# A change to a kernel

A Trainium2 kernel in raw Bass. Each change is traced through the code before it is run; then its result is given, and at the end why.

## The inputs

From the reference program:

~~~python
kernel_name = 'mk_dlrm_tower_d1_rec_r8_636a32'
~~~

The reference program's inputs, by name, type and shape:

~~~text
dense_ctx: float32 [512, 16]
ids: int32 [512, 27]
tbl_0: float32 [1250, 128]
tbl_1: float32 [12500, 128]
tbl_2: float32 [125000, 128]
tbl_3: float32 [1000, 128]
tbl_4: float32 [1000, 128]
tbl_5: float32 [1250, 128]
tbl_6: float32 [1250, 128]
tbl_7: float32 [1000, 128]
tbl_8: float32 [1000, 128]
tbl_9: float32 [1250, 128]
tbl_10: float32 [1250, 128]
tbl_11: float32 [12500, 128]
tbl_12: float32 [1000, 128]
tbl_13: float32 [1000, 128]
tbl_14: float32 [12500, 128]
tbl_15: float32 [12500, 128]
tbl_16: float32 [1000, 128]
tbl_17: float32 [1250, 128]
tbl_18: float32 [1250, 128]
tbl_19: float32 [1000, 128]
tbl_20: float32 [1000, 128]
tbl_21: float32 [1250, 128]
tbl_22: float32 [12500, 128]
tbl_23: float32 [1250, 128]
tbl_24: float32 [12500, 128]
tbl_25: float32 [1250, 128]
tbl_26: float32 [1000, 128]
W_top1: float32 [367, 512]
b_top1: float32 [512]
W_top2: float32 [512, 256]
b_top2: float32 [256]
W_top3: float32 [256, 1]
~~~

## The kernel

This version passes the check below. Parts that the changes do not touch are left out, as marked.

~~~python
from contextlib import ExitStack
import concourse.bass as bass
from concourse import mybir
F32 = mybir.dt.float32
F32R = mybir.dt.float32r
I32 = mybir.dt.int32
U32 = mybir.dt.uint32
ALU = mybir.AluOpType
ACT = mybir.ActivationFunctionType
P = 128
QUAD = 32
QUADS = P // QUAD
BANK = 512
TGROUP = 4
EXACT_ROWS = 4096
ROWBUFS = 24
WARMUP = 5
WARM_AGAIN = 5
TABLEBUFS = 4
HOTBUFS = 16
HIGHS_FIRST = 4
HOTS_FIRST = 2
BOTH_FIRST = 3
LOW_PIECE = 4
# ... lines 25 to 47 stand in the diff
    DROWS, B = dense.shape[1:]
    D = gathered[0].shape[1]
    H1 = w1.shape[2]
    H2 = w2.shape[2]
    OB1, OB2 = H1 // P, H2 // P
    PR = 125
# ... lines 54 to 56 left out
    FIRST = [sum(WIDTH[:p]) for p in range(NSETS)]
    PER_ROW = [picked[FIRST[p]].shape[0] // PR for p in range(NSETS)]
    HOT = [sum(PER_ROW[:p]) for p in range(NSETS + 1)]
    MOST = max(PER_ROW)
    SET_OF = [p for p in range(NSETS) for _ in range(WIDTH[p])]
    BLOCKS = P // QUADS
    REGION = 16
    REGIONS = BLOCKS // REGION
    assert D == P and B == CHUNKS * P == BANK and F <= QUAD - DROWS and OB1 == 4 and OB2 == 2
    assert HOT[WHOLE] % HOTBUFS == MOST and WHOLE % 2 == 1 and min(WIDTH[WHOLE:]) == PAIR
    assert min(PER_ROW) == MOST and MOST % LOW_PIECE == 0 and max(WIDTH) <= PAIR and HOT[NSETS] - HOT[WHOLE] == HOTBUFS == 2 * MOST and HALVED == 2
    assert all(picked[i].shape[0] == PR * PER_ROW[SET_OF[i]] <= EXACT_ROWS for i in range(K))
    LOW = low_columns(F)
    MOVED = moved_row(1, F)
# ... lines 71 to 93 stand in the diff
        def ps(name, shape):
            return ctx.enter_context(nc.psum_tensor(name, shape, F32))
        def sem(name):
            return ctx.enter_context(nc.semaphore(name))
        idx = sb("idx", [P, CHUNKS, F - K], I32)
        rows = sb("rows", [P, ROWBUFS, D])
        with ExitStack() as loading:
            ids_int = sb("ids_int", [P, B], I32, within=loading)
        embT = sb("embT", [P, B, QUAD])
        pairs = sb("pairs", [P, CHUNKS, TILES, P])
        ident = sb("ident", [P, P])
# ... lines 105 to 107 left out
        with ExitStack() as picking:
            table = sb("table", [PR, TABLEBUFS, MOST, D], within=picking)
            ids_f = sb("ids_f", [P, B], F32R, within=picking)
            chooser = sb("chooser", [P, K], F32R, within=picking)
            rownum = sb("rownum", [PR, MOST], within=picking)
            wanted = sb("wanted", [PR, 2, PAIR, B], within=picking)
            high = sb("high", [PR, 2, PAIR, MOST, D], F32R, within=picking)
            low = sb("low", [PR, 2, PAIR, MOST, D], F32R, within=picking)
            onehot = sb("onehot", [PR, HOTBUFS, PAIR, B], F32R, within=picking)
        w1_sb = sb("w1_sb", [P, TILES, H1])
        w2_sb = sb("w2_sb", [P, OB1, H2])
        stage = sb("stage", [LOW, 2, LOW, P])
        h1 = sb("h1", [P, 2, OB1, P])
        h2 = sb("h2", [P, 2, OB2, P])
        y_sb = sb("y_sb", [1, B])
        acc = ps("acc", [P, 4, BANK])
        wide = ps("wide", [P, 2, BANK])
        tp = ps("tp", [P, 2, TGROUP, P])
        s_ids = sem("s_ids")
# ... lines 127 to 129 left out
        s_w2 = sem("s_w2")
        s_small = sem("s_small")
        s_dense = sem("s_dense")
# ... lines 133 to 142 stand in the diff
        s_spreadfirst = sem("s_spreadfirst")
        s_wanted = sem("s_wanted")
        s_wantedsecond = sem("s_wantedsecond")
# ... lines 146 to 149 left out
        s_used = sem("s_used")
        s_half = sem("s_half")
        s_pickout = sem("s_pickout")
# ... lines 153 to 164 stand in the diff
        s_h2 = sem("s_h2")
        s_h2out = [sem(f"s_h2out{i}") for i in range(2)]
        s_yacc = sem("s_yacc")
        s_yout = sem("s_yout")
        def h1_order(c):
            return (0, 1, 2, 3) if c % 2 == 0 else (2, 3, 0, 1)
        def h1_bank(c, o):
            return tp[:, o, 0, :] if c == LASTC and o < 2 else acc[:, o, 0:P]
        def h2_bank(c, o):
            return h1_bank(c, h1_order(c)[o])
        def y_bank(c):
            return h2_bank(c, 0)[0:1]
        def h1_done(c, o):
            return c * OB1 + h1_order(c).index(o) + 1
        def h1_left(c, o):
            return 2 * c + h1_order(c).index(o) // 2 + 1
        def moved_count(c):
            return 16 * MOVES * (c // 2 + 1)
# ... lines 183 to 186 left out
        def products(h, columns):
            return wide[:, h, 0:REGION * columns].rearrange("p (g n) -> p g n", g=REGION)
        def sample(c, s, g):
            return c * P + s * BLOCKS + g
        def of_sample(c, s, g, a, b):
# ... lines 192 to 218 stand in the diff
            return copy(stage[:, c % 2, :, b0:b0 + REGION],
# ... lines 220 to 243 stand in the diff
        def _(sp):
            def load_table(i):
                if i >= TABLEBUFS:
                    sp.wait_ge(s_low, i - TABLEBUFS + 1)
                k = PER_ROW[SET_OF[i]]
                rows_of = picked[i].rearrange("(p k) d -> p k d", k=k)
                cut = PR // 16 * 16
                for a, b in ((0, cut), (cut, PR)):
                    sp.dma_start(table[a:b, i % TABLEBUFS, 0:k, :], rows_of[a:b]).then_inc(s_table[i % TABLEBUFS], 16)
            sp.dma_start(idx[:, :, :], ids).then_inc(s_ids, 16)
            sp.wait_ge(s_idszero, 1)
            sp.dma_start(ids_int[0:K, :], ids_picked).then_inc(s_idsp, 16)
            for i in range(K):
                load_table(i)
            sp.dma_start(w3_sb[:, :], w3).then_inc(s_small, 16)
            sp.dma_start(b1_sb[:, :], b1).then_inc(s_small, 16)
            sp.dma_start(b2_sb[:, :], b2).then_inc(s_small, 16)
            sp.wait_ge(s_cleared, 1)
            for r in range(TILES):
                sp.dma_start(pairs[P - DROWS:P, :, r, :],
                             dense[r].rearrange("d (c b) -> d c b", c=CHUNKS)).then_inc(s_dense, 16)
            sp.wait_ge(s_low, K)
            sp.dma_start(w1_sb[:, :, :], w1).then_inc(s_w1, 16)
            sp.dma_start(w2_sb[:, :, :], w2).then_inc(s_w2, 16)
            def move(c):
                for j, (first, last) in enumerate(MOVED_SETS):
                    at = QUAD * j + moved_row(j, F)
                    sp.dma_start(pairs[at:at + last, c, 0:last - first + 1, :],
                                 stage[0:last, c % 2, first - 1:last, :]).then_inc(s_moved[c % 2], 16)
# ... lines 273 to 275 left out
            for c in range(CHUNKS):
                for e in range(2):
                    if c < STAGED:
                        sp.wait_ge(s_pairs[e], REGIONS * (c + 1))
                    else:
                        sp.wait_ge(s_stage[e], c - STAGED + 1)
                        if c < LASTC:
                            sp.wait_ge(s_pairs[e], REGIONS * c + 1)
                move(c)
            for c in range(CHUNKS):
                store_y(c)
            sp.wait_ge(s_y, 16 * CHUNKS)
        @block.gpsimd
        def _(pool):
            nc.gpsimd.iota(rownum[:, :], base=0, pattern=[[1, MOST]], channel_multiplier=MOST,
                           allow_small_or_imprecise_dtypes=True).then_inc(s_rownum, 1)
            nc.gpsimd.memset(ident[:, :], 0.0).then_inc(s_zeroident, 1)
            pool.wait_ge(s_zeroident, 1)
            nc.gpsimd.affine_select(out=ident[:, :], in_=ident[:, :], compare_op=ALU.not_equal, fill=1.0,
# ... lines 295 to 301 stand in the diff
                            pool.wait_ge(s_tp, groups_before(n - ROWBUFS))
                        pool.indirect_dma_start(
# ... lines 304 to 309 stand in the diff
                if p >= 1:
                    pe.wait_ge(s_wanted, p)
                if p == 1:
                    pe.wait_ge(s_wantedsecond, 1)
                for t in range(WIDTH[p]):
                    last = nc.tensor.matmul(wide[:, t, :], chooser[:, FIRST[p] + t:FIRST[p] + t + 1].to_broadcast([P, P]), ids_f[:, :],
# ... lines 316 to 319 left out
            def pick(p):
                def times(part, t, k, start, stop):
                    return nc.tensor.matmul(acc[:, pick_bank(p, t), :], part[:, p % 2, t, k, :],
# ... lines 323 to 325 left out
                first = HIGHS_FIRST if p == 0 else 1
                for t in range(WIDTH[p]):
                    pe.wait_ge(s_high, FIRST[p] + t + 1)
                    for k in range(first):
# ... lines 330 to 340 left out
                for k in range(first, PER_ROW[p]):
# ... lines 342 to 344 left out
                    for t in range(WIDTH[p]):
                        times(high, t, k, False, False)
                        last = times(low, t, k, False, k == PER_ROW[p] - 1)
                    last.then_inc(s_used, 1)
            def pick_half(p, half, k0, k1):
                cols = slice(half * (B // 2), (half + 1) * (B // 2))
# ... lines 351 to 357 left out
                for k in range(k0, k1):
# ... lines 359 to 362 left out
                    for t in range(WIDTH[p]):
                        for part in (high, low):
                            last = nc.tensor.matmul(acc[:, pick_bank(p, t), cols], part[:, p % 2, t, k, :],
                                                    onehot[:, (HOT[p] + k) % HOTBUFS, t, cols],
                                                    start=(k == 0 and part is high),
                                                    stop=(k == PER_ROW[p] - 1 and part is low))
# ... lines 369 to 395 stand in the diff
                        pe.wait_ge(s_emb[bank], (groups + 1 - bank) // 2)
                    if n >= 2:
                        for e in range(2):
                            pe.wait_ge(s_pairs[e], n - 1)
                for g in range(part * (REGION // 2), (part + 1) * (REGION // 2)):
                    for s in range(QUADS):
                        last = nc.tensor.matmul(products(h, columns)[QUAD * s:QUAD * s + columns, g, :],
                                                of_sample(c, s, h * REGION + g, 0, columns),
# ... lines 404 to 422 stand in the diff
                                            start=(r == 0), stop=(r == TILES - 1))
                if r == TILES - 1:
                    last.then_inc(s_h1, 1)
            def bank_free(c, o):
                if c == 0:
                    pe.wait_ge(s_halfout, 2 * HALVED)
# ... lines 429 to 435 stand in the diff
                    pe.wait_ge(s_h2out[1], c)
                else:
                    pe.wait_ge(s_h1out[o % 2], h1_left(c - 1, o))
            def layer1(c, blocks):
                pe.wait_ge(s_moved[c % 2], moved_count(c))
                if c == STAGED:
                    for e in range(2):
                        pe.wait_ge(s_pairs[e], REGIONS * (c + 1))
# ... lines 444 to 449 stand in the diff
                    i = order[n]
                    pe.wait_ge(s_h1out[i % 2], h1_left(c, i))
                    for o in range(OB2):
                        if n == 0 and o == 1:
                            pe.wait_ge(s_h1out[order[1] % 2], h1_left(c, order[1]))
# ... lines 455 to 458 left out
            def layer3(c):
                for i in range(OB2):
                    pe.wait_ge(s_h2out[i], c + 1)
                    last = nc.tensor.matmul(y_bank(c), w3_sb[:, i:i + 1], h2[:, c % 2, i, :],
                                            start=(i == 0), stop=(i == OB2 - 1))
                last.then_inc(s_yacc, 1)
            pe.wait_ge(s_ident, 1)
            for _ in range(WARMUP):
                nc.tensor.matmul(acc[:, 0, 0:P], ident[:, :], ident[:, :], start=True, stop=True)
# ... lines 468 to 470 left out
            for _ in range(WARM_AGAIN):
# ... lines 472 to 501 left out
            gram(1, 0, 0)
            pick_half(b, 1, 4, 6)
            gram(1, 0, 1)
            pick_half(b, 1, 6, MOST)
            gram(1, 1, 0)
            transposes(10)
            gram(1, 1, 1)
            pe.wait_ge(s_w1, 16)
            pe.wait_ge(s_small, 48)
            pe.wait_ge(s_dense, 16 * TILES)
            layer1(0, h1_order(0))
# ... lines 513 to 516 left out
            layer3(0)
            transposes(13)
            layer1(1, h1_order(1))
            transposes(14)
            layer2(1, (0, 1))
            gram(2, 0, 0)
            layer2(1, (2, 3))
# ... lines 524 to 559 stand in the diff
            def one_hot(p, k):
                n = HOT[p] + k
                if n >= HOTBUFS:
# ... lines 563 to 566 left out
            def both_hot(half, k, done):
                cols = slice(half * (B // 2), (half + 1) * (B // 2))
                return nc.vector.tensor_scalar(onehot[:, k:k + MOST + 1:MOST, :, cols], wanted[:, :, :, cols],
                                               rownum[:, k:k + 1], None, ALU.is_equal).then_inc(done, 1)
            def split_low(i):
# ... lines 572 to 576 left out
                for a in range(0, k, LOW_PIECE):
                    last = nc.vector.tensor_tensor(low[:, p % 2, t, a:a + LOW_PIECE, :],
                                                   table[:, i % TABLEBUFS, a:a + LOW_PIECE, :],
                                                   high[:, p % 2, t, a:a + LOW_PIECE, :].bitcast(F32), ALU.subtract)
                last.then_inc(s_low, 1)
            def transposed(n):
                dve.wait_ge(s_tp, n + 1)
                emb_out(nc.vector.tensor_copy, n).then_inc(s_emb[n % 2], 1)
            def gram_out(c, h):
                dve.wait_ge(s_gram, c * REGIONS + h + 1)
                if c >= 2 and h == 0:
                    dve.wait_ge(s_moved[c % 2], moved_count(c - 2))
                pairs_out(nc.vector.tensor_copy, c, h, (0, 1)).then_inc(s_pairs[0], 1)
# ... lines 590 to 614 stand in the diff
                        dve.wait_ge(s_h1, h1_done(c, o))
                        nc.vector.tensor_scalar(h1[:, c % 2, o, :], h1_bank(c, o), b1_sb[:, o:o + 1], 0.0,
                                                ALU.add, ALU.max).then_inc(s_h1out[0], 1)
            def h2_block(c):
                dve.wait_ge(s_h2, c * OB2 + 1)
                nc.vector.tensor_scalar(h2[:, c % 2, 0, :], h2_bank(c, 0), b2_sb[:, 0:1], 0.0,
                                        ALU.add, ALU.max).then_inc(s_h2out[0], 1)
            def y_row(c):
                dve.wait_ge(s_yacc, c + 1)
                nc.vector.tensor_copy(y_sb[0:1, c * P:(c + 1) * P], y_bank(c)).then_inc(s_yout, 1)
            nc.vector.memset(ids_int[:, :], 0).then_inc(s_idszero, 1)
            dve.wait_ge(s_ident, 1)
            nc.vector.tensor_copy(chooser[:, :], ident[:, 0:K]).then_inc(s_chooser, 1)
# ... lines 628 to 630 left out
            nc.vector.tensor_copy(wanted[:, 0, 1, :], wide[0:PR, 1, :]).then_inc(s_wantedsecond, 1)
# ... lines 632 to 648 left out
                        split_low(FIRST[WHOLE + 1] + t)
                dve.wait_ge(s_used, HOT[WHOLE - 1] + k + 1)
                both_hot(0, k, s_onehot)
# ... lines 652 to 657 stand in the diff
            dve.wait_ge(s_onehot_rest, MOST)
            gram_out(0, 0)
            transposed(9)
# ... lines 661 to 664 left out
            h1_blocks(0, h1_order(0))
            h2_block(0)
            transposed(12)
            y_row(0)
            h1_blocks(1, h1_order(1))
            transposed(14)
# ... lines 671 to 693 stand in the diff
            def split_high(i):
                p, t = SET_OF[i], i - FIRST[SET_OF[i]]
                k = PER_ROW[p]
# ... lines 697 to 699 left out
                nc.scalar.copy(high[:, p % 2, t, 0:k, :], table[:, i % TABLEBUFS, 0:k, :]).then_inc(s_high, 1)
            def wanted_out(p):
# ... lines 702 to 704 left out
                nc.scalar.copy(wanted[:, p % 2, 0:WIDTH[p], :], wide[0:PR, 0:WIDTH[p], :]).then_inc(s_wanted, 1)
            def picked_out(p):
                act.wait_ge(s_used, HOT[p + 1])
                bank = pick_bank(p, 0)
                nc.scalar.copy(embT[:, :, FIRST[p]:FIRST[p] + WIDTH[p]],
                               acc[:, bank:bank + WIDTH[p], :].rearrange("d t b -> d b t"),
                               ).then_inc(s_pickout, 1)
            def half_out(p, half):
                act.wait_ge(s_half, half_done(p, half))
                cols = slice(half * (B // 2), (half + 1) * (B // 2))
                bank = pick_bank(p, 0)
                nc.scalar.copy(embT[:, cols, FIRST[p]:FIRST[p] + WIDTH[p]],
                               acc[:, bank:bank + WIDTH[p], cols].rearrange("d t b -> d b t"),
                               ).then_inc(s_halfout, 1)
            def transposed(n):
                act.wait_ge(s_tp, n + 1)
                emb_out(nc.scalar.copy, n).then_inc(s_emb[n % 2], 1)
            def gram_out(c, h):
                act.wait_ge(s_gram, c * REGIONS + h + 1)
                if c >= 2 and h == 0:
                    act.wait_ge(s_moved[c % 2], moved_count(c - 2))
                pairs_out(nc.scalar.copy, c, h, (2, 3)).then_inc(s_pairs[1], 1)
# ... lines 727 to 749 stand in the diff
                        act.wait_ge(s_h1, h1_done(c, o))
                        nc.scalar.activation(h1[:, c % 2, o, :], h1_bank(c, o), ACT.Relu,
                                             bias=b1_sb[:, o:o + 1]).then_inc(s_h1out[1], 1)
# ... lines 753 to 757 left out
            nc.scalar.copy(wanted[:, 0, 0, :], wide[0:PR, 0, :]).then_inc(s_wanted, 1)
# ... lines 759 to 764 left out
            for p in range(WHOLE):
# ... lines 766 to 776 left out
                if p == 0:
                    nc.scalar.mul(pairs[:, :, :, :].rearrange("p c r b -> p (c r b)"),
                                  ident[:, 0:1].to_broadcast([P, CHUNKS * TILES * P]), 0.0).then_inc(s_cleared, 1)
# ... lines 780 to 792 left out
            h1_blocks(0, h1_order(0))
# ... lines 794 to 796 left out
            h1_blocks(1, h1_order(1))
            h2_block(1)
# ... lines 799 to 815 stand in the diff
    import numpy as np
    import concourse.bacc as bacc
    from concourse.bass_utils import run_bass_kernel_spmd
    ids, dense, w1 = inputs["ids"], inputs["dense_ctx"], inputs["W_top1"]
    B, F = ids.shape
    h1 = w1.shape[1]
    drows = dense.shape[1] // TILES
    order = slot_order(F)
    slot_of = {t: n for n, t in enumerate(order)}
    placed = np.zeros((QUADS, QUAD, TILES, h1), w1.dtype)
    pair = 0
    for t in range(F):
        for u in range(t + 1, F):
            lower, upper = sorted((slot_of[t], slot_of[u]))
            placed[pair_place(lower, upper, F)] = w1[pair]
# ... lines 831 to 838 stand in the diff
        "b1": inputs["b_top1"].reshape(-1, P).T,
        "w2": inputs["W_top2"].reshape(h1 // P, P, -1).transpose(1, 0, 2),
        "b2": inputs["b_top2"].reshape(-1, P).T,
        "w3": inputs["W_top3"].reshape(-1, P).T,
# ... lines 843 to 848 stand in the diff
        a = np.ascontiguousarray(a)
        arrays[f"in_{name}_dram"] = a
        ap[name] = nc.dram_tensor(f"in_{name}_dram", a.shape, mybir.dt.from_np(a.dtype), kind="ExternalInput").ap()
# ... lines 852 to 857 stand in the diff
~~~

## The check

Each version is built for the chip and then run in the instruction-level simulator with its race detector on. The run must end, and the outputs must be finite and agree with the reference within bounds. A version can fail by a data race, a semaphore race, a deadlock, NaN or inf, wrong values, a read of memory that it has not written, or a refusal by the build. The simulator fills memory that was never written with NaN and refuses most reads of bytes that still belong to an earlier tile.

## Change 1, to the kernel above

~~~diff
--- before.py
+++ after.py
@@ -25,23 +25,27 @@
 TILES = 4
 PAIR = 2
 HALVED = 2
-LATE_TILES = 2
+QUARTERS = 4
 MOVED_SETS = ((1, 4), (5, 7), (8, 10))
 SETS = ((3, 4), (7, 8), (12, 13), (16, 19), (20, 26))
 PICKED = tuple(t for tables in SETS for t in tables)
+ALONE = 2
 def low_columns(features):
     return features - 1 - QUADS * TILES
+def first_upper(j):
+    return {0: 8, 1: 0, 2: 1, 3: 9}[j]
 def pair_place(lower, upper, features):
-    low = low_columns(features)
-    if upper > low:
-        return (upper - low - 1) % QUADS, lower, (upper - low - 1) // QUADS
+    n = upper - low_columns(features) - 1
+    if n >= 0:
+        j = 1 + n % 2 if n < 8 else 3 * (n % 2)
+        return j, lower, (n - first_upper(j)) // 2
     j = [first <= upper <= last for first, last in MOVED_SETS].index(True)
     return j, moved_row(j, features) + lower, upper - MOVED_SETS[j][0]
 def moved_row(j, features):
     return features - 1 if j == 0 else features - 1 - QUADS
 def slot_order(features):
-    return list(PICKED) + [t for t in range(features) if t not in PICKED]
-def dlrm_tower(nc, ids, ids_picked, dense, picked, gathered, w1, b1, w2, b2, w3, out):
+    return list(PICKED) + [ALONE] + [t for t in range(features) if t not in PICKED and t != ALONE]
+def dlrm_tower(nc, ids, ids_picked, dense, picked, gathered, joined, w1, b1, w2, b2, w3, out):
     K = len(picked)
     F = K + len(gathered)
     CHUNKS = ids.shape[1]
@@ -71,23 +75,25 @@
     MOVES = len(MOVED_SETS)
     assert LOW == MOVED_SETS[-1][1] and CHUNKS == 4
     assert all(moved_row(j, F) + last <= QUAD for j, (first, last) in enumerate(MOVED_SETS))
-    assert all(last - first + 1 <= (TILES if j == 0 else TILES - 1) for j, (first, last) in enumerate(MOVED_SETS))
+    assert all(last - first + 1 <= TILES for first, last in MOVED_SETS)
+    assert QUADS == 4 and TILES == 4 and LOW + 8 <= MOVED and LOW + QUADS * TILES + 1 == F
     assert w1.shape[1] == TILES
-    LATE = F - QUADS * LATE_TILES
-    LATE_COLUMNS = F - LATE
     GROUP_STARTS = [K + n for n in (0, 3, 6, 9, 13, 17)]
     GROUPS = list(zip(GROUP_STARTS[:-1], GROUP_STARTS[1:]))
     NG = len(GROUPS)
-    END = CHUNKS * NG - 1
     LASTC = CHUNKS - 1
+    ALONE_GROUP = LASTC * NG
     STAGED = LASTC - 1
-    EARLY_GROUPS = LASTC * NG + sum(b <= LATE for a, b in GROUPS)
-    HALF = TGROUP // 2
-    assert REGION * (LATE - 1) <= BANK
+    PART = P // QUARTERS
+    STRIP = PART // QUADS
+    PARTS = F - K - 1
+    WHOLES = QUARTERS // 2
     WHILE_PICKING = (1, 3, 5, 6, 7)
     assert NG == 5 and LOW <= K and max(b - a for a, b in GROUPS) <= TGROUP and NSETS == 5
-    assert GROUP_STARTS[NG] == F and LATE in GROUP_STARTS and GROUP_STARTS[NG - 1] == F - TGROUP
-    assert BLOCKS * LATE_COLUMNS <= BANK
+    assert GROUP_STARTS[NG] == F and PARTS == TGROUP * len(joined) and QUARTERS == len(joined) == TGROUP == P // QUAD
+    assert (CHUNKS * (F - K) - 1 - ROWBUFS) // (F - K) < LASTC and LASTC * NG % 2 == 1
+    assert all(table.shape[0] < 1 << 24 for table in joined)
+    assert P + STRIP * (F - 1) + STRIP * (F - 1 - LOW) <= BANK and P + PART // 2 * LOW <= BANK
     with ExitStack() as ctx:
         def sb(name, shape, dt=F32, within=ctx):
             return within.enter_context(nc.sbuf_tensor(name, shape, dt))
@@ -133,10 +139,12 @@
         s_y = sem("s_y")
         s_rownum = sem("s_rownum")
         s_table = [sem(f"s_table{i}") for i in range(TABLEBUFS)]
-        s_gath = [[sem(f"s_gath{c}_{q}") for q in range(NG)] for c in range(CHUNKS)]
+        s_gath = [[sem(f"s_gath{c}_{q}") for q in range(NG if c < LASTC else 1)] for c in range(CHUNKS)]
+        s_quarter = [[sem(f"s_quarter{q}_{i}") for i in range(2)] for q in range(QUARTERS)]
         s_zeroident = sem("s_zeroident")
         s_ident = sem("s_ident")
         s_cleared = sem("s_cleared")
+        s_offset = sem("s_offset")
         s_idsf = sem("s_idsf")
         s_chooser = sem("s_chooser")
         s_spread = sem("s_spread")
@@ -153,12 +161,14 @@
         s_halfout = sem("s_halfout")
         s_tp = sem("s_tp")
         s_emb = [sem(f"s_emb{i}") for i in range(2)]
-        s_embend = [sem(f"s_embend_{e}") for e in ("dve", "act")]
+        s_qtp = [sem(f"s_qtp{i}") for i in range(2)]
+        s_qemb = [sem(f"s_qemb_{e}") for e in ("dve", "act")]
+        s_qgram = sem("s_qgram")
+        s_lowgram = sem("s_lowgram")
+        s_qpairs = [sem(f"s_qpairs_{e}") for e in ("dve", "act")]
         s_gram = sem("s_gram")
         s_pairs = [sem(f"s_pairs_{e}") for e in ("dve", "act")]
         s_stage = [sem(f"s_stage_{e}") for e in ("dve", "act")]
-        s_lategram = sem("s_lategram")
-        s_late = [sem(f"s_late_{e}") for e in ("dve", "act")]
         s_moved = [sem(f"s_moved{i}") for i in range(2)]
         s_h1 = sem("s_h1")
         s_h1out = [sem(f"s_h1out{i}") for i in range(2)]
@@ -192,27 +202,30 @@
             return embT[:, sample(c, s, g):sample(c, s, g) + 1, a:b].rearrange("d o t -> d (o t)")
         def row(c, t):
             return rows[:, (c * (F - K) + t - K) % ROWBUFS, :]
+        def quarter_row(q, f):
+            return rows[:, (LASTC * (F - K) + 1 + q * TGROUP + f) % ROWBUFS, :]
+        def group(n):
+            return GROUPS[n % NG] if n < ALONE_GROUP else (K, K + 1)
         def groups_before(n):
             c, t = n // (F - K), n % (F - K) + K
             return c * NG + sum(a <= t for a, b in GROUPS)
         def emb_out(copy, n):
-            c, (a, b) = n // NG, GROUPS[n % NG]
+            c, (a, b) = n // NG, group(n)
             return copy(embT[:, c * P:(c + 1) * P, a:b], tp[:, n % 2, 0:b - a, :].rearrange("d t b -> d b t"))
-        def end_out(copy, bank):
-            a = F - TGROUP + HALF * bank
-            return copy(embT[:, LASTC * P:(LASTC + 1) * P, a:a + HALF],
-                        tp[:, bank, 0:HALF, :].rearrange("d t b -> d b t"))
-        def columns_out(copy, c, h, s, rows_of, tiles, quadrants=range(QUADS)):
+        def quarter_out(copy, q, f0, f1):
+            b0 = LASTC * P + q * PART
+            a = K + 1
+            return copy(embT[:, b0:b0 + PART, a + TGROUP * f0:a + TGROUP * f1],
+                        tp[:, q % 2, f0:f1, :].rearrange("d f (i m) -> d m (f i)", m=PART))
+        def kept_rows(j):
+            return MOVED if j in (1, 2) else F - 1
+        def columns_out(copy, c, h, s):
             b0 = s * BLOCKS + h * REGION
-            for j in quadrants:
-                last = copy(pairs[QUAD * j:QUAD * j + rows_of.shape[0], c, tiles, b0:b0 + REGION],
-                            rows_of[:, :, j:j + QUADS * (tiles.stop - tiles.start - 1) + 1:QUADS]
+            for j in range(QUADS):
+                n = LOW + first_upper(j)
+                last = copy(pairs[QUAD * j:QUAD * j + kept_rows(j), c, :, b0:b0 + REGION],
+                            products(h, F - 1)[QUAD * s:QUAD * s + kept_rows(j), :, n:n + 2 * TILES - 1:2]
                             .rearrange("p g r -> p r g"))
-            return last
-        def some_quadrants(copy, c, h, strips, quadrants):
-            for s in strips:
-                last = columns_out(copy, c, h, s, products(h, F - 1)[QUAD * s:QUAD * s + F - 1, :, LOW:F - 1],
-                                   slice(0, TILES), quadrants)
             return last
         def stage_out(copy, c, h, s, columns):
             b0 = s * BLOCKS + h * REGION
@@ -220,24 +233,39 @@
                         products(h, columns)[QUAD * s:QUAD * s + LOW, :, 0:LOW].rearrange("p g r -> p r g"))
         def pairs_out(copy, c, h, strips):
             for s in strips:
-                columns_out(copy, c, h, s, products(h, F - 1)[QUAD * s:QUAD * s + F - 1, :, LOW:F - 1], slice(0, TILES))
+                columns_out(copy, c, h, s)
                 last = stage_out(copy, c, h, s, F - 1)
             return last
-        def early_out(copy, h, strips):
-            for s in strips:
-                last = columns_out(copy, LASTC, h, s, products(h, LATE - 1)[QUAD * s:QUAD * s + LATE - 1, :, LOW:LATE - 1],
-                                   slice(0, TILES - LATE_TILES))
+        def found_first():
+            return acc[:, 2:4, P:P + STRIP * (F - 1)].rearrange("p q (g n) -> p q g n", n=F - 1)
+        def found_later(q):
+            a = P + STRIP * (F - 1)
+            return acc[:, 2 + q % 2, a:a + STRIP * (F - 1 - LOW)].rearrange("p (g n) -> p g n", g=STRIP)
+        def found_low():
+            return acc[:, 0, P:P + PART // 2 * LOW].rearrange("p (g n) -> p g n", n=LOW)
+        def low_out(copy, s):
+            b0 = WHOLES * PART + s * (PART // 2)
+            return copy(stage[:, LASTC % 2, :, b0:b0 + PART // 2],
+                        found_low()[QUAD * s:QUAD * s + LOW, :, :].rearrange("p g r -> p r g"))
+        def first_stage_out(copy, s):
+            return copy(stage[:, LASTC % 2, :, 0:WHOLES * PART]
+                        .rearrange("p r (q b) -> p r q b", q=WHOLES)[:, :, :, s * STRIP:(s + 1) * STRIP],
+                        found_first()[QUAD * s:QUAD * s + LOW, :, :, 0:LOW].rearrange("p q g r -> p r q g"))
+        def first_out(copy, s):
+            for j in range(QUADS):
+                n = LOW + first_upper(j)
+                last = copy(pairs[QUAD * j:QUAD * j + kept_rows(j), LASTC, :, 0:WHOLES * PART]
+                            .rearrange("p r (q b) -> p r q b", q=WHOLES)[:, :, :, s * STRIP:(s + 1) * STRIP],
+                            found_first()[QUAD * s:QUAD * s + kept_rows(j), :, :, n:n + 2 * TILES - 1:2]
+                            .rearrange("p q g r -> p r q g"))
             return last
-        def late_out(copy, tiles, quadrants, strips):
-            r0, r1 = tiles
-            count = F - 1 if r1 == TILES else MOVED
-            found = wide[:, 0, 0:BLOCKS * LATE_COLUMNS].rearrange("p (g n) -> p g n", n=LATE_COLUMNS)
-            for s in strips:
-                for j in quadrants:
-                    n = QUADS * (r0 - TILES + LATE_TILES) + j
-                    last = copy(pairs[QUAD * j:QUAD * j + count, LASTC, r0:r1, s * BLOCKS:(s + 1) * BLOCKS],
-                                found[QUAD * s:QUAD * s + count, :, n:n + QUADS * (r1 - r0 - 1) + 1:QUADS]
-                                .rearrange("p g r -> p r g"))
+        def later_out(copy, q, s):
+            b0 = q * PART + s * STRIP
+            for j in range(QUADS):
+                n = first_upper(j)
+                last = copy(pairs[QUAD * j:QUAD * j + kept_rows(j), LASTC, :, b0:b0 + STRIP],
+                            found_later(q)[QUAD * s:QUAD * s + kept_rows(j), :, n:n + 2 * TILES - 1:2]
+                            .rearrange("p g r -> p r g"))
             return last
         block = ctx.enter_context(nc.Block())
         @block.sync
@@ -295,7 +323,7 @@
                                     base=0, pattern=[[-1, P]], channel_multiplier=1).then_inc(s_ident, 1)
             pool.wait_ge(s_ids, 16)
             for c in range(CHUNKS):
-                for q, (a, b) in enumerate(GROUPS):
+                for q, (a, b) in enumerate(GROUPS if c < LASTC else [(K, K + 1)]):
                     for t in range(a, b):
                         n = c * (F - K) + t - K
                         if n >= ROWBUFS:
@@ -304,6 +332,15 @@
                             row(c, t), None, gathered[t - K],
                             bass.IndirectOffsetOnAxis(ap=idx[:, c, t - K:t - K + 1].bitcast(U32), axis=0),
                         ).then_inc(s_gath[c][q], 16)
+            pool.wait_ge(s_offset, 1)
+            for q in range(QUARTERS):
+                for f in range(TGROUP):
+                    m = 1 + q * TGROUP + f
+                    pool.wait_ge(s_tp, groups_before(LASTC * (F - K) + m - ROWBUFS))
+                    pool.indirect_dma_start(
+                        quarter_row(q, f), None, joined[f],
+                        bass.IndirectOffsetOnAxis(ap=idx[:, LASTC, m:m + 1].bitcast(U32), axis=0),
+                    ).then_inc(s_quarter[q][f // (TGROUP - 1)], 16)
         @block.tensor
         def _(pe):
             def spread(p):
@@ -369,27 +406,27 @@
                 if k1 == PER_ROW[p]:
                     last.then_inc(s_half, 1)
             def transposes(n):
-                c, (a, b) = n // NG, GROUPS[n % NG]
+                c, (a, b) = n // NG, group(n)
                 pe.wait_ge(s_gath[c][n % NG], 16 * (b - a))
                 if n >= 2:
                     pe.wait_ge(s_emb[n % 2], n // 2)
                 for t in range(a, b):
                     last = nc.tensor.transpose(tp[:, n % 2, t - a, :], row(c, t), ident[:, :])
                 last.then_inc(s_tp, 1)
-            def last_transposes():
-                pe.wait_ge(s_gath[LASTC][NG - 1], 16 * TGROUP)
-                for n in range(TGROUP):
-                    bank = n // HALF
-                    if n == HALF * bank:
-                        pe.wait_ge(s_emb[bank], (END + 1 - bank) // 2)
-                    last = nc.tensor.transpose(tp[:, bank, n % HALF, :], row(LASTC, F - TGROUP + n),
-                                               ident[:, :])
-                    if n == HALF * bank + HALF - 1:
-                        last.then_inc(s_tp, 1)
+            def quarter_transposes(q, part):
+                f0, f1 = ((0, TGROUP - 1), (TGROUP - 1, TGROUP))[part]
+                pe.wait_ge(s_quarter[q][part], 16 * (f1 - f0))
+                if q < 2:
+                    pe.wait_ge(s_emb[q], (ALONE_GROUP + 1) // 2)
+                else:
+                    pe.wait_ge(s_qemb[part], q - 1)
+                for f in range(f0, f1):
+                    last = nc.tensor.transpose(tp[:, q % 2, f, :], quarter_row(q, f), ident[:, :])
+                last.then_inc(s_qtp[part], 1)
             def gram(c, h, part):
                 n = c * REGIONS + h
-                columns = F - 1 if c < LASTC else LATE - 1
-                groups = NG * (c + 1) if c < LASTC else EARLY_GROUPS
+                columns = F - 1
+                groups = NG * (c + 1)
                 if part == 0:
                     pe.wait_ge(s_halfout, HALVED * (c // 2 + 1))
                     for bank in range(2):
@@ -404,19 +441,30 @@
                                                 of_sample(c, s, h * REGION + g, 1, columns + 1), start=True, stop=True)
                 if part == 1:
                     last.then_inc(s_gram, 1)
-            def late_gram(part):
-                if part == 0:
-                    for e in range(2):
-                        pe.wait_ge(s_embend[e], 1)
-                        pe.wait_ge(s_emb[e], (END + 1 - e) // 2)
-                        pe.wait_ge(s_pairs[e], REGIONS * LASTC + 1)
-                for g in range(part * (BLOCKS // 2), (part + 1) * (BLOCKS // 2)):
+            def low_gram():
+                pe.wait_ge(s_emb[ALONE_GROUP % 2], (ALONE_GROUP + 1) // 2)
+                for g in range(PART // 2):
                     for s in range(QUADS):
-                        last = nc.tensor.matmul(wide[QUAD * s:QUAD * s + F - 1, 0, g * LATE_COLUMNS:(g + 1) * LATE_COLUMNS],
-                                                of_sample(LASTC, s, g, 0, F - 1),
-                                                of_sample(LASTC, s, g, LATE, F), start=True, stop=True)
-                if part == 1:
-                    last.then_inc(s_lategram, 1)
+                        b = LASTC * P + WHOLES * PART + s * (PART // 2) + g
+                        last = nc.tensor.matmul(found_low()[QUAD * s:QUAD * s + LOW, g, :],
+                                                embT[:, b:b + 1, 0:LOW].rearrange("d o t -> d (o t)"),
+                                                embT[:, b:b + 1, 1:LOW + 1].rearrange("d o t -> d (o t)"),
+                                                start=True, stop=True)
+                last.then_inc(s_lowgram, 1)
+            def quarter_gram(q):
+                if q == 0:
+                    pe.wait_ge(s_emb[ALONE_GROUP % 2], (ALONE_GROUP + 1) // 2)
+                for e in range(2):
+                    pe.wait_ge(s_qemb[e], q + 1)
+                for g in range(STRIP):
+                    for s in range(QUADS):
+                        b = LASTC * P + q * PART + s * STRIP + g
+                        place = found_first()[:, q] if q < WHOLES else found_later(q)
+                        last = nc.tensor.matmul(place[QUAD * s:QUAD * s + F - 1, g, :],
+                                                embT[:, b:b + 1, 0:F - 1].rearrange("d o t -> d (o t)"),
+                                                embT[:, b:b + 1, (1 if q < WHOLES else LOW + 1):F]
+                                                .rearrange("d o t -> d (o t)"), start=True, stop=True)
+                last.then_inc(s_qgram, 1)
             def layer1_tiles(c, o, tiles):
                 for r in tiles:
                     last = nc.tensor.matmul(h1_bank(c, o), w1_sb[:, r, o * P:(o + 1) * P], pairs[:, c, r, :],
@@ -429,7 +477,8 @@
                     return
                 before = h1_order(c - 1)
                 if c == LASTC and o < 2:
-                    pe.wait_ge(s_embend[o], 1)
+                    for e in range(2):
+                        pe.wait_ge(s_qemb[e], QUARTERS - 1 + o)
                 elif o == before[0]:
                     pe.wait_ge(s_yout, c)
                 elif o == before[1]:
@@ -444,6 +493,14 @@
                 for o in blocks:
                     bank_free(c, o)
                     layer1_tiles(c, o, range(TILES))
+            def last_layer1(o, b0, b1):
+                if b0 == 0:
+                    bank_free(LASTC, o)
+                for r in range(TILES):
+                    last = nc.tensor.matmul(h1_bank(LASTC, o)[:, b0:b1], w1_sb[:, r, o * P:(o + 1) * P],
+                                            pairs[:, LASTC, r, b0:b1], start=(r == 0), stop=(r == TILES - 1))
+                if b1 == P:
+                    last.then_inc(s_h1, 1)
             def layer2(c, steps=range(OB1)):
                 order = h1_order(c)
                 for n in steps:
@@ -524,36 +581,38 @@
             gram(2, 0, 1)
             transposes(15)
             gram(2, 1, 0)
+            gram(2, 1, 1)
             layer3(1)
-            gram(2, 1, 1)
-            transposes(16)
-            transposes(17)
-            gram(LASTC, 0, 0)
-            gram(LASTC, 0, 1)
-            gram(LASTC, 1, 0)
-            gram(LASTC, 1, 1)
-            layer1(2, h1_order(2)[0:2])
-            transposes(18)
-            layer1(2, h1_order(2)[2:4])
+            quarter_transposes(0, 0)
+            quarter_transposes(0, 1)
+            low_gram()
+            quarter_gram(0)
+            quarter_transposes(1, 0)
+            quarter_transposes(1, 1)
+            quarter_gram(1)
+            layer1(2, h1_order(2))
+            quarter_transposes(2, 0)
+            quarter_transposes(2, 1)
             layer2(2, (0, 1))
-            last_transposes()
+            quarter_gram(2)
             layer2(2, (2, 3))
-            late_gram(0)
-            late_gram(1)
+            quarter_transposes(3, 0)
+            quarter_transposes(3, 1)
             pe.wait_ge(s_moved[LASTC % 2], moved_count(LASTC))
             for e in range(2):
-                pe.wait_ge(s_pairs[e], REGIONS * CHUNKS)
-            for o in h1_order(LASTC):
-                bank_free(LASTC, o)
-                layer1_tiles(LASTC, o, range(TILES - LATE_TILES))
-            for n in range(LATE_TILES):
-                r = TILES - LATE_TILES + n
-                for e in range(2):
-                    pe.wait_ge(s_late[e], n + 1)
-                for o in h1_order(LASTC):
-                    layer1_tiles(LASTC, o, range(r, r + 1))
+                pe.wait_ge(s_qpairs[e], 2)
+            ready = (QUARTERS - 1) * PART
+            order = h1_order(LASTC)
+            last_layer1(order[0], 0, ready)
+            quarter_gram(QUARTERS - 1)
+            for o in order[1:]:
+                last_layer1(o, 0, ready)
+            layer3(2)
+            for e in range(2):
+                pe.wait_ge(s_qpairs[e], QUARTERS - 1)
+            for o in order:
+                last_layer1(o, ready, P)
             layer2(LASTC)
-            layer3(2)
             layer3(LASTC)
         @block.vector
         def _(dve):
@@ -590,25 +649,33 @@
             def staged(c, h):
                 dve.wait_ge(s_gram, c * REGIONS + h + 1)
                 for s in (0, 1):
-                    stage_out(nc.vector.tensor_copy, c, h, s, F - 1)
-                some_quadrants(nc.vector.tensor_copy, c, h, (0, 1), range(1, QUADS - 1)).then_inc(s_stage[0], 1)
-            def parted(c, h):
-                some_quadrants(nc.vector.tensor_copy, c, h, (0, 1), (0, QUADS - 1)).then_inc(s_pairs[0], 1)
-            def early_stage(part):
-                dve.wait_ge(s_gram, LASTC * REGIONS + part + 1)
-                if part == 0:
-                    dve.wait_ge(s_moved[LASTC % 2], moved_count(LASTC - 2))
+                    last = stage_out(nc.vector.tensor_copy, c, h, s, F - 1)
+                last.then_inc(s_stage[0], 1)
+            def rest_out(c, h):
                 for s in (0, 1):
-                    last = stage_out(nc.vector.tensor_copy, LASTC, part, s, LATE - 1)
-                if part == REGIONS - 1:
-                    last.then_inc(s_stage[0], 1)
-            def early_columns(part):
-                early_out(nc.vector.tensor_copy, part, (0, 1)).then_inc(s_pairs[0], 1)
-            def late_part():
-                dve.wait_ge(s_lategram, 1)
-                late_out(nc.vector.tensor_copy, (TILES - LATE_TILES, TILES), (0, QUADS - 1), (0, 1))
-                for r in range(TILES - LATE_TILES, TILES):
-                    late_out(nc.vector.tensor_copy, (r, r + 1), range(1, QUADS - 1), (0, 1)).then_inc(s_late[0], 1)
+                    last = columns_out(nc.vector.tensor_copy, c, h, s)
+                last.then_inc(s_pairs[0], 1)
+            def quarter_transposed(q):
+                dve.wait_ge(s_qtp[0], q + 1)
+                quarter_out(nc.vector.tensor_copy, q, 0, TGROUP - 1).then_inc(s_qemb[0], 1)
+            def low_staged():
+                dve.wait_ge(s_lowgram, 1)
+                dve.wait_ge(s_moved[LASTC % 2], moved_count(LASTC - 2))
+                for s in (0, 1):
+                    low_out(nc.vector.tensor_copy, s)
+            def first_quarters():
+                dve.wait_ge(s_qgram, WHOLES)
+                for s in (0, 1):
+                    last = first_stage_out(nc.vector.tensor_copy, s)
+                last.then_inc(s_stage[0], 1)
+                for s in (0, 1):
+                    last = first_out(nc.vector.tensor_copy, s)
+                last.then_inc(s_qpairs[0], 1)
+            def later_quarter(q):
+                dve.wait_ge(s_qgram, q + 1)
+                for s in (0, 1):
+                    last = later_out(nc.vector.tensor_copy, q, s)
+                last.then_inc(s_qpairs[0], 1)
             def h1_blocks(c, blocks):
                 for o in blocks:
                     if o % 2 == 0:
@@ -652,6 +719,14 @@
             for k in range(MOST):
                 both_hot(1, k, s_onehot_rest)
             transposed(6)
+            dve.wait_ge(s_ids, 16)
+            for f in range(TGROUP):
+                begins = 0
+                for i in range(1, TGROUP):
+                    begins += gathered[1 + f * TGROUP + i - 1].shape[0]
+                    part = idx[i * PART:(i + 1) * PART, LASTC, 1 + f:1 + PARTS:TGROUP]
+                    last = nc.vector.tensor_scalar(part, part, begins, None, ALU.add)
+            last.then_inc(s_offset, 1)
             transposed(7)
             dve.wait_ge(s_cleared, 1)
             dve.wait_ge(s_small, 48)
@@ -671,23 +746,21 @@
             h2_block(1)
             gram_out(2, 0)
             staged(2, 1)
-            transposed(16)
             y_row(1)
-            parted(2, 1)
-            early_stage(0)
-            early_columns(0)
-            early_stage(1)
-            early_columns(1)
-            h1_blocks(2, h1_order(2)[0:2])
-            transposed(18)
-            h1_blocks(2, h1_order(2)[2:4])
-            dve.wait_ge(s_tp, END + 1)
-            end_out(nc.vector.tensor_copy, 0).then_inc(s_embend[0], 1)
+            quarter_transposed(0)
+            rest_out(2, 1)
+            low_staged()
+            quarter_transposed(1)
+            first_quarters()
+            h1_blocks(2, h1_order(2))
+            quarter_transposed(2)
+            later_quarter(2)
+            quarter_transposed(3)
             h2_block(2)
-            late_part()
+            later_quarter(3)
+            y_row(2)
             h1_blocks(LASTC, h1_order(LASTC))
             h2_block(LASTC)
-            y_row(2)
             y_row(LASTC)
         @block.scalar
         def _(act):
@@ -727,23 +800,33 @@
             def staged(c, h):
                 act.wait_ge(s_gram, c * REGIONS + h + 1)
                 for s in (2, 3):
-                    stage_out(nc.scalar.copy, c, h, s, F - 1)
-                some_quadrants(nc.scalar.copy, c, h, (2, 3), range(1, QUADS - 1)).then_inc(s_stage[1], 1)
-            def early_stage(part):
-                act.wait_ge(s_gram, LASTC * REGIONS + part + 1)
-                if part == 0:
-                    act.wait_ge(s_moved[LASTC % 2], moved_count(LASTC - 2))
+                    last = stage_out(nc.scalar.copy, c, h, s, F - 1)
+                last.then_inc(s_stage[1], 1)
+            def rest_out(c, h):
                 for s in (2, 3):
-                    last = stage_out(nc.scalar.copy, LASTC, part, s, LATE - 1)
-                if part == REGIONS - 1:
-                    last.then_inc(s_stage[1], 1)
-            def early_columns(part):
-                early_out(nc.scalar.copy, part, (2, 3)).then_inc(s_pairs[1], 1)
-            def late_part():
-                act.wait_ge(s_lategram, 1)
-                late_out(nc.scalar.copy, (TILES - LATE_TILES, TILES), (0, QUADS - 1), (2, 3))
-                for r in range(TILES - LATE_TILES, TILES):
-                    late_out(nc.scalar.copy, (r, r + 1), range(1, QUADS - 1), (2, 3)).then_inc(s_late[1], 1)
+                    last = columns_out(nc.scalar.copy, c, h, s)
+                last.then_inc(s_pairs[1], 1)
+            def quarter_transposed(q):
+                act.wait_ge(s_qtp[1], q + 1)
+                quarter_out(nc.scalar.copy, q, TGROUP - 1, TGROUP).then_inc(s_qemb[1], 1)
+            def low_staged():
+                act.wait_ge(s_lowgram, 1)
+                act.wait_ge(s_moved[LASTC % 2], moved_count(LASTC - 2))
+                for s in (2, 3):
+                    low_out(nc.scalar.copy, s)
+            def first_quarters():
+                act.wait_ge(s_qgram, WHOLES)
+                for s in (2, 3):
+                    last = first_stage_out(nc.scalar.copy, s)
+                last.then_inc(s_stage[1], 1)
+                for s in (2, 3):
+                    last = first_out(nc.scalar.copy, s)
+                last.then_inc(s_qpairs[1], 1)
+            def later_quarter(q):
+                act.wait_ge(s_qgram, q + 1)
+                for s in (2, 3):
+                    last = later_out(nc.scalar.copy, q, s)
+                last.then_inc(s_qpairs[1], 1)
             def h1_blocks(c, blocks):
                 for o in blocks:
                     if o % 2 == 1:
@@ -799,17 +882,17 @@
             gram_out(2, 0)
             transposed(15)
             staged(2, 1)
-            transposed(17)
-            some_quadrants(nc.scalar.copy, 2, 1, (2, 3), (0, QUADS - 1)).then_inc(s_pairs[1], 1)
-            early_stage(0)
-            early_columns(0)
-            early_stage(1)
-            early_columns(1)
+            quarter_transposed(0)
+            rest_out(2, 1)
+            low_staged()
+            quarter_transposed(1)
+            first_quarters()
             h1_blocks(2, h1_order(2))
-            act.wait_ge(s_tp, END + 2)
-            end_out(nc.scalar.copy, 1).then_inc(s_embend[1], 1)
+            quarter_transposed(2)
+            later_quarter(2)
             h2_block(2)
-            late_part()
+            quarter_transposed(3)
+            later_quarter(3)
             h1_blocks(LASTC, h1_order(LASTC))
             h2_block(LASTC)
 def kernel(**inputs):
@@ -831,8 +914,12 @@
             pair += 1
     placed[QUADS - 1, QUAD - drows:] = w1[pair:].reshape(TILES, drows, h1).transpose(1, 0, 2)
     K = len(PICKED)
+    part = P // QUARTERS
+    laid_ids = np.array(ids[:, order[K:]].reshape(B // P, P, F - K).transpose(1, 0, 2))
+    laid_ids[:, -1, 1:] = (np.asarray(ids)[-P:, order[K + 1:]].reshape(QUARTERS, part, TGROUP, TGROUP)
+                           .transpose(3, 1, 0, 2).reshape(P, QUARTERS * TGROUP))
     laid = {
-        "ids": ids[:, order[K:]].reshape(B // P, P, F - K).transpose(1, 0, 2),
+        "ids": laid_ids,
         "ids_picked": ids[:, order[:K]].T,
         "dense": dense.T.reshape(TILES, drows, B),
         "w1": placed.reshape(P, TILES, h1),
@@ -843,6 +930,9 @@
     }
     for t in range(F):
         laid[f"tbl_{t}"] = inputs[f"tbl_{t}"]
+    for f in range(TGROUP):
+        first = K + 1 + f * TGROUP
+        laid[f"join_{f}"] = np.concatenate([inputs[f"tbl_{t}"] for t in order[first:first + TGROUP]])
     nc = bacc.Bacc("TRN2", target_bir_lowering=False, num_devices=1)
     arrays, ap = {}, {}
     for name, a in laid.items():
@@ -852,6 +942,7 @@
     out = nc.dram_tensor("out_y_dram", (B // P, 1, P), F32, kind="ExternalOutput").ap()
     tables = [ap[f"tbl_{t}"] for t in order]
     dlrm_tower(nc, ap["ids"], ap["ids_picked"], ap["dense"], tables[:K], tables[K:],
+               [ap[f"join_{f}"] for f in range(TGROUP)],
                ap["w1"], ap["b1"], ap["w2"], ap["b2"], ap["w3"], out)
     r = run_bass_kernel_spmd(nc, [arrays], core_ids=[0])
     return r.results[0]["out_y_dram"].reshape(B, 1)
~~~

### Trace

1. The hunks in order.
 - Constants and host helpers: `QUARTERS`, `ALONE`, `first_upper`, a new `pair_place` and `slot_order`.
 - Asserts, `PART`, `STRIP`, `ALONE_GROUP`.
 - Semaphores: `s_quarter`, `s_offset`, `s_qtp`, `s_qemb`, `s_qgram`, `s_lowgram`, `s_qpairs` added; `s_embend`, `s_late`, `s_lategram` removed.
 - Copies: `quarter_out`, `columns_out` with `kept_rows`, `found_first/later/low` in acc banks 2, 3 and 0.
 - Pool: only one table gathered in chunk 3, then 16 joined gathers.
 - PE: `quarter_transposes`, `low_gram`, `quarter_gram`, split `last_layer1`.
 - DVE and ACT: new bodies and order, plus the index offset. Host: `laid_ids`, `join_f`.

2. Numbers. K=10, F=27, F-K=17, LOW=10, MOVED=22, REGIONS=2, PART=32, STRIP=8, LASTC=3, ALONE_GROUP=15. The asserts give 10+8<=22, 10+16+1=27, 128+208+128=464<=512, 128+160=288<=512 and (68-1-24)//17=2<3. All hold.

3. Does column placement agree with the host? For n=0..7, j is 1 or 2 and r=n//2. For n=8..15, j is 0 or 3. The device reads `n:n + 2 * TILES - 1:2` with n=LOW+first_upper(j); for j=3 that is 19,21,23,25 of 26 columns. Uppers in quadrants 1 and 2 reach 18, so lowers stay under 18, inside the 22 rows kept. The moved rows start at 22 (26 in quadrant 0), disjoint from every `columns_out`. Tile 3 rows left alone hold the zeros of `s_cleared`. Agreement.

4. `move(2)` waits `s_stage` 1 and `s_pairs` 5. `staged(2, 1)` now increments after the stage copies, and `rest_out` may overlap the move because the rows differ (0..21 or 0..25 against 22+ or 26+). `move(3)` waits `s_stage` 2, raised after `first_stage_out`. `low_staged` precedes it on each engine, and those queues are strict FIFO. WAR on stage buffer 1: `low_staged` waits `moved_count(1)`=48. Held.

5. Joined indices. The host transpose gives partition i*32+m, column 1+4q+f, holding the id of sample 32q+m in table order[11+4f+i]. The offset adds the sizes of gathered[1+4f .. 4f+i] to `idx[i*32:(i+1)*32, 3, 1+f:17:4]`. That is what `np.concatenate` needs, and fp32 arithmetic is exact under the asserted 1<<24. DVE waits `s_ids`, Pool waits `s_offset`. Column 0 of chunk 3, which the alone gather may still read, is untouched.

6. Row slots. m=1 is n=52, slot 4, previously n=28: `groups_before(28)`=5+4=9. m=16 is n=67, previously n=43: 10+4=14. `s_tp` reaches 16 through `transposes(15)`. Each `s_quarter` is waited at its full total, 48 or 16, so no partial DMA count can pass.

7. Transposed layout: `d f (i m) -> d m (f i)` has strides 128 and 32, so (f i) merges as one step of 32. Destination columns 11+4f+i match the tables. ALONE lands in column 10 by `emb_out(15)`, and `low_gram` waits `s_emb[1]`>=8, satisfied by odd groups 1..15. Picked columns were covered when `gram(2, …)` waited `s_halfout` 4.

8. tp reuse by bytes. q=0 and 1 wait `s_emb` 8. q=2 waits `s_qemb` 1, q=3 waits 2; `quarter_gram(0)` and `(1)` already waited both engines. `last_layer1` on o=0 waits `s_qemb` 3 and on o=1 waits 4. Bytes are ordered.

9. Are the acc bytes ordered? `low_gram` writes bank 0, columns 128..287; bank 0's block of chunk 1 was drained before `layer2(1)`. `quarter_gram(0)` writes bank 2 after `s_qemb[0]` 1, which DVE raises after `y_row(1)`. `found_later(2)` uses columns 336..463, apart from `found_first`. Layer outputs use 0..127. No byte is touched unordered.

10. Accumulate bits: could a `start=True` break an open group? While `layer2(2)` is open in banks 0 and 1, PE issues `quarter_gram(2)`, bank 2 only, and no transposes there. `last_layer1` closes columns 0..95 before starting 96..127; clearing bits leaves data. `quarter_gram(3)` in bank 3 comes between closed groups. Sums survive.

11. Same bank, different columns. After `quarter_gram(1)`, PE enters `layer1(2, …)`, whose waits are `s_moved[0]` 96, `s_pairs` 6, `s_h1out`, `s_yout` and `s_h2out`. None follows `first_quarters`, so a write to acc[:, 2, 0:128] can coincide with DVE and ACT reading acc[:, 2:4, 128:336]. Likewise `quarter_transposes(q, 1)` writes f=3 while DVE reads f=0..2 of that 2 KiB bank, and ACT reads f=3 beside DVE. The Trainium skill's PSUM page says such bank-and-quadrant overlap of two engines raises an error on silicon whatever the columns. Whether this check treats disjoint bytes of one bank as a conflict is not settled by printed lines; the half-column `pick_half`/`half_out` pair has a similar shape, but its ordering lies in omitted lines. This stays the open risk.

12. Deadlock walk. PE `layer3(1)` gives `y_row(1)`, then `quarter_transposed(0)`, then `quarter_gram(0)`. `low_staged` needs `s_lowgram`, already issued. `quarter_gram(1)` gives `first_quarters`, then `move(3)`. `layer1(2)` gives `h1_blocks(2)`, then `quarter_transposed(2)`, `quarter_gram(2)` and `later_quarter(2)`, so `s_qpairs` is 2. ACT's `h2_block(2)` precedes `quarter_transposed(3)`, and PE finishes `layer2(2)` first. `quarter_gram(3)` gives `s_qpairs` 3, while `layer3(2)` serves `y_row(2)`. No cycle.

13. Partial operands: `last_layer1(…, 0, 96)` reads samples 0..95, filled at `s_qpairs` 2 plus `move(3)`; `later_out` of quarter 3 writes 96..127 only. PE then waits 3. `first_out` uses the partition plus three free dimensions, and partition starts are 0, 32, 64, 96.

14. Weighing. Counts, layout, indices and bytes close. The only fault candidate is the bank sharing of step 11, which would be met first at `quarter_transposes(0, 1)`. The riskiest byte access is the `tp` reuse, closed by `pe.wait_ge(s_qemb[part], q - 1)` and the earlier `quarter_gram` waits. A pass is forecast, with a data race through the banks as the alternative.

Verdict before the run: it passes the check (chance of passing: 62 in 100).

### Result

The version failed with a data race.

~~~text
PsumBankConflict: PSUM bank conflict (core 0): DVE READ(tp) and the earlier PE WRITE(tp) both use PSUM bank 6, partitions 0-31, and nothing orders them: the earlier instruction is PE instruction #736 and engine DVE is only synchronized with PE instructions through #735.
Prior Instruction I-1295 :  PE Matmult wait:S[s_emb0]>=8 out=[dt.float32@tp_set+384:[[1024, 128], [1, 128]]] in=[dt.float32@ident_set:[[128, 128], [1, 128]], dt.float32@rows_set+896:[[3072, 128], [1, 128]]] start_tensor_calc=True stop_tensor_calc=True is_transpose=True tile_size=(128, 128) tile_position=(0, 0)  update:S[s_qtp1]++1
Current Instruction I-1833 : DVE TensorCopy wait:S[s_qtp0]>=1 out=[dt.float32@embT_set+12299:[[16384, 128], [32, 32], [1, 12]]] in=[dt.float32@tp_set:[[1024, 128], [1, 32], [32, 12]]]  update:S[s_qemb_dve]++1
~~~

## Trying a fix

Step 11 found this. PE #736, the f=3 transpose counted by `s_qtp1`, writes bank 6 while DVE, past `s_qtp0`>=1 and synchronized through #735, reads f=0..2. Its ACT/DVE and acc siblings need ordering or separate banks or quadrants; bank 3 also clashes between `later_quarter(3)` and `last_layer1(3)`.

~~~diff
--- before.py
+++ after.py
@@ -213,9 +213,9 @@
             c, (a, b) = n // NG, group(n)
             return copy(embT[:, c * P:(c + 1) * P, a:b], tp[:, n % 2, 0:b - a, :].rearrange("d t b -> d b t"))
-        def quarter_out(copy, q, f0, f1):
+        def quarter_out(copy, q, d0, d1):
             b0 = LASTC * P + q * PART
             a = K + 1
-            return copy(embT[:, b0:b0 + PART, a + TGROUP * f0:a + TGROUP * f1],
-                        tp[:, q % 2, f0:f1, :].rearrange("d f (i m) -> d m (f i)", m=PART))
+            return copy(embT[d0:d1, b0:b0 + PART, a:a + PARTS],
+                        tp[d0:d1, q % 2, :, :].rearrange("d f (i m) -> d m (f i)", m=PART))
         def kept_rows(j):
             return MOVED if j in (1, 2) else F - 1
@@ -420,5 +420,6 @@
                     pe.wait_ge(s_emb[q], (ALONE_GROUP + 1) // 2)
                 else:
-                    pe.wait_ge(s_qemb[part], q - 1)
+                    for e in range(2):
+                        pe.wait_ge(s_qemb[e], q - 1)
                 for f in range(f0, f1):
                     last = nc.tensor.transpose(tp[:, q % 2, f, :], quarter_row(q, f), ident[:, :])
@@ -477,4 +478,7 @@
                     return
                 before = h1_order(c - 1)
+                if c == STAGED and o >= 2:
+                    for e in range(2):
+                        pe.wait_ge(s_qpairs[e], 1)
                 if c == LASTC and o < 2:
                     for e in range(2):
@@ -604,7 +608,8 @@
             ready = (QUARTERS - 1) * PART
             order = h1_order(LASTC)
-            last_layer1(order[0], 0, ready)
+            for o in order[:2]:
+                last_layer1(o, 0, ready)
             quarter_gram(QUARTERS - 1)
-            for o in order[1:]:
+            for o in order[2:]:
                 last_layer1(o, 0, ready)
             layer3(2)
@@ -657,6 +662,7 @@
                 last.then_inc(s_pairs[0], 1)
             def quarter_transposed(q):
-                dve.wait_ge(s_qtp[0], q + 1)
-                quarter_out(nc.vector.tensor_copy, q, 0, TGROUP - 1).then_inc(s_qemb[0], 1)
+                for part in range(2):
+                    dve.wait_ge(s_qtp[part], q + 1)
+                quarter_out(nc.vector.tensor_copy, q, 0, P // 2).then_inc(s_qemb[0], 1)
             def low_staged():
                 dve.wait_ge(s_lowgram, 1)
@@ -808,6 +814,7 @@
                 last.then_inc(s_pairs[1], 1)
             def quarter_transposed(q):
-                act.wait_ge(s_qtp[1], q + 1)
-                quarter_out(nc.scalar.copy, q, TGROUP - 1, TGROUP).then_inc(s_qemb[1], 1)
+                for part in range(2):
+                    act.wait_ge(s_qtp[part], q + 1)
+                quarter_out(nc.scalar.copy, q, P // 2, P).then_inc(s_qemb[1], 1)
             def low_staged():
                 act.wait_ge(s_lowgram, 1)
~~~

Both readers now follow all four transposes and use separate quadrants. `first_quarters` is awaited before layer 1 of chunk 2 enters banks 2 and 3. Both acc blocks of chunk 3 take columns 0..95 before `quarter_gram(3)`, and their next writes follow `s_qpairs` 3. `low_staged` is already covered by `s_qemb` 2. The added waits close no cycle. The remaining risk is a later fault, in values or in a left-out order, hidden until now. Chance of passing: 80 in 100.

The patched version passed the check.

The run confirms that the whole patch passes the check; it was not run on a chip. The patch cures the reported fault. It gives up DVE's start on f=0..2 while f=3 is pending, and delays `quarter_gram(3)` behind one more `last_layer1`. The new `s_qtp[0]` and cross-engine `s_qemb` waits add no needed order. The `acc` hunks were not tested alone, so neither is proven. The printed lines show no further place to mend.

## Why change 1 failed

The deciding rule is on the Trainium skill's PSUM page: two engines must not be in one bank and quadrant at once, whatever the columns. By that page a chip raises `PSUM_COLLISION` and may return wrong data whenever the accesses overlap in time. Before the change, `last_transposes` gave each engine its own bank: `end_out` read bank 0 on DVE and bank 1 on ACT, each behind its own `s_tp` count.

The trace in hindsight. Step 11 found the pair, then left it open: "Whether this check treats disjoint bytes of one bank as a conflict is not settled by printed lines". That sentence is true of the printed check, which lists a data race but does not mention banks. Still, the step had an unordered pair in hand, and the PSUM page's unit is bank and quadrant, so step 14 should have forecast a data race rather than a pass. Steps 8 and 9 asked only about bytes ("Bytes are ordered"), the wrong unit. Step 9 also says that bank 0's block of chunk 1 was drained before `layer2(1)`. `layer2(1, (0, 1))` waits only for blocks 2 and 3, and it is `layer2(1, (2, 3))` that waits for block 0. This is still ahead of `low_gram`, so the slip does no harm.

The pair that step 11 names first also stands in the code, though no run shows it: `layer1(2, …)` may enter `acc` bank 2 before `first_quarters` has read it. Step 11 left out another, in bank 3: `last_layer1(3, 0, ready)` comes right after `quarter_gram(3)`, whose products `later_quarter(3)` may still be reading. The patched version orders the first by `s_qpairs` 1 in `bank_free`, and the other by placing that block's first part ahead of the products.

To carry over. When a change splits one PSUM bank's writes between two semaphores, or packs products beside layer outputs, check every cross-engine pair by bank and 32-partition quadrant, and either order the pair or move one side to another bank or quadrant. Disjoint columns do not close the question.
